# Semaphore counters of the layer pipeline (bank fills, layer 0, x2, spread, g, z1/z2) rebased by one, on all five engine programs

A Trainium2 kernel in raw Bass, reviewed for correctness before it was run.

## The reference

~~~python
import numpy as np
import jax
import jax.numpy as jnp
def _softmax(x, axis=-1):
    return jax.nn.softmax(x, axis=axis)
def _gelu(x):
    return jax.nn.gelu(x, approximate=True)
def _silu(x):
    return jax.nn.silu(x)
def _sigmoid(x):
    return jax.nn.sigmoid(x)
def _layernorm(x, axis=-1, eps=1e-05):
    m = jnp.mean(x, axis=axis, keepdims=True)
    v = jnp.var(x, axis=axis, keepdims=True)
    return (x - m) / jnp.sqrt(v + eps)
def _scatter_add(tgt, idx, src, axis=0):
    return tgt.at[idx].add(src)
def _segment_sum(src, seg, n):
    return jax.ops.segment_sum(src, seg, n)
kernel_name = 'mk_dlrm_tower_d1_rec_r8_26ed45'
def setup_inputs(seed: int=0):
    np.random.seed(seed)
    _w = jnp.asarray
    def _rec_inputs():
        import jax
        import jax.numpy as jnp
        _tk = jax.random.key(seed)
        dense_ctx = jax.random.normal(jax.random.fold_in(_tk, 190), (512, 16), jnp.float32)
        ids = jnp.stack([jax.random.randint(jax.random.fold_in(_tk, 200 + f), (512,), 0, v, jnp.int32) for f, v in enumerate([1000, 125000, 1250, 125000, 1250, 125000, 12500, 1000, 1000, 12500, 125000, 1000, 1000, 12500, 125000, 12500, 125000, 12500, 12500, 125000, 1000, 1000, 12500, 1250, 1000, 12500, 1250, 1000, 125000, 1250, 125000, 1250, 125000, 12500, 1250, 1250, 1250, 125000, 1250])], axis=1)
        tbl_0 = 0.05 * jax.random.normal(jax.random.fold_in(_tk, 500 + 0), (1000, 16), jnp.float32)
        tbl_1 = 0.05 * jax.random.normal(jax.random.fold_in(_tk, 500 + 1), (125000, 16), jnp.float32)
        tbl_2 = 0.05 * jax.random.normal(jax.random.fold_in(_tk, 500 + 2), (1250, 16), jnp.float32)
        tbl_3 = 0.05 * jax.random.normal(jax.random.fold_in(_tk, 500 + 3), (125000, 16), jnp.float32)
        tbl_4 = 0.05 * jax.random.normal(jax.random.fold_in(_tk, 500 + 4), (1250, 16), jnp.float32)
        tbl_5 = 0.05 * jax.random.normal(jax.random.fold_in(_tk, 500 + 5), (125000, 16), jnp.float32)
        tbl_6 = 0.05 * jax.random.normal(jax.random.fold_in(_tk, 500 + 6), (12500, 16), jnp.float32)
        tbl_7 = 0.05 * jax.random.normal(jax.random.fold_in(_tk, 500 + 7), (1000, 16), jnp.float32)
        tbl_8 = 0.05 * jax.random.normal(jax.random.fold_in(_tk, 500 + 8), (1000, 16), jnp.float32)
        tbl_9 = 0.05 * jax.random.normal(jax.random.fold_in(_tk, 500 + 9), (12500, 16), jnp.float32)
        tbl_10 = 0.05 * jax.random.normal(jax.random.fold_in(_tk, 500 + 10), (125000, 16), jnp.float32)
        tbl_11 = 0.05 * jax.random.normal(jax.random.fold_in(_tk, 500 + 11), (1000, 16), jnp.float32)
        tbl_12 = 0.05 * jax.random.normal(jax.random.fold_in(_tk, 500 + 12), (1000, 16), jnp.float32)
        tbl_13 = 0.05 * jax.random.normal(jax.random.fold_in(_tk, 500 + 13), (12500, 16), jnp.float32)
        tbl_14 = 0.05 * jax.random.normal(jax.random.fold_in(_tk, 500 + 14), (125000, 16), jnp.float32)
        tbl_15 = 0.05 * jax.random.normal(jax.random.fold_in(_tk, 500 + 15), (12500, 16), jnp.float32)
        tbl_16 = 0.05 * jax.random.normal(jax.random.fold_in(_tk, 500 + 16), (125000, 16), jnp.float32)
        tbl_17 = 0.05 * jax.random.normal(jax.random.fold_in(_tk, 500 + 17), (12500, 16), jnp.float32)
        tbl_18 = 0.05 * jax.random.normal(jax.random.fold_in(_tk, 500 + 18), (12500, 16), jnp.float32)
        tbl_19 = 0.05 * jax.random.normal(jax.random.fold_in(_tk, 500 + 19), (125000, 16), jnp.float32)
        tbl_20 = 0.05 * jax.random.normal(jax.random.fold_in(_tk, 500 + 20), (1000, 16), jnp.float32)
        tbl_21 = 0.05 * jax.random.normal(jax.random.fold_in(_tk, 500 + 21), (1000, 16), jnp.float32)
        tbl_22 = 0.05 * jax.random.normal(jax.random.fold_in(_tk, 500 + 22), (12500, 16), jnp.float32)
        tbl_23 = 0.05 * jax.random.normal(jax.random.fold_in(_tk, 500 + 23), (1250, 16), jnp.float32)
        tbl_24 = 0.05 * jax.random.normal(jax.random.fold_in(_tk, 500 + 24), (1000, 16), jnp.float32)
        tbl_25 = 0.05 * jax.random.normal(jax.random.fold_in(_tk, 500 + 25), (12500, 16), jnp.float32)
        tbl_26 = 0.05 * jax.random.normal(jax.random.fold_in(_tk, 500 + 26), (1250, 16), jnp.float32)
        tbl_27 = 0.05 * jax.random.normal(jax.random.fold_in(_tk, 500 + 27), (1000, 16), jnp.float32)
        tbl_28 = 0.05 * jax.random.normal(jax.random.fold_in(_tk, 500 + 28), (125000, 16), jnp.float32)
        tbl_29 = 0.05 * jax.random.normal(jax.random.fold_in(_tk, 500 + 29), (1250, 16), jnp.float32)
        tbl_30 = 0.05 * jax.random.normal(jax.random.fold_in(_tk, 500 + 30), (125000, 16), jnp.float32)
        tbl_31 = 0.05 * jax.random.normal(jax.random.fold_in(_tk, 500 + 31), (1250, 16), jnp.float32)
        tbl_32 = 0.05 * jax.random.normal(jax.random.fold_in(_tk, 500 + 32), (125000, 16), jnp.float32)
        tbl_33 = 0.05 * jax.random.normal(jax.random.fold_in(_tk, 500 + 33), (12500, 16), jnp.float32)
        tbl_34 = 0.05 * jax.random.normal(jax.random.fold_in(_tk, 500 + 34), (1250, 16), jnp.float32)
        tbl_35 = 0.05 * jax.random.normal(jax.random.fold_in(_tk, 500 + 35), (1250, 16), jnp.float32)
        tbl_36 = 0.05 * jax.random.normal(jax.random.fold_in(_tk, 500 + 36), (1250, 16), jnp.float32)
        tbl_37 = 0.05 * jax.random.normal(jax.random.fold_in(_tk, 500 + 37), (125000, 16), jnp.float32)
        tbl_38 = 0.05 * jax.random.normal(jax.random.fold_in(_tk, 500 + 38), (1250, 16), jnp.float32)
        _rk = jax.random.fold_in(_tk, 7)
        W_top1 = 0.0606339 * jax.random.normal(jax.random.fold_in(_tk, 801), (272, 512), jnp.float32)
        W_top2 = 0.0441942 * jax.random.normal(jax.random.fold_in(_tk, 802), (512, 256), jnp.float32)
        W_top3 = 0.0625 * jax.random.normal(jax.random.fold_in(_tk, 803), (256, 1), jnp.float32)
        b_top1 = jnp.zeros((512,), jnp.float32)
        b_top2 = jnp.zeros((256,), jnp.float32)
        return (dense_ctx, ids, tbl_0, tbl_1, tbl_2, tbl_3, tbl_4, tbl_5, tbl_6, tbl_7, tbl_8, tbl_9, tbl_10, tbl_11, tbl_12, tbl_13, tbl_14, tbl_15, tbl_16, tbl_17, tbl_18, tbl_19, tbl_20, tbl_21, tbl_22, tbl_23, tbl_24, tbl_25, tbl_26, tbl_27, tbl_28, tbl_29, tbl_30, tbl_31, tbl_32, tbl_33, tbl_34, tbl_35, tbl_36, tbl_37, tbl_38, W_top1, b_top1, W_top2, b_top2, W_top3)
    dense_ctx, ids, tbl_0, tbl_1, tbl_2, tbl_3, tbl_4, tbl_5, tbl_6, tbl_7, tbl_8, tbl_9, tbl_10, tbl_11, tbl_12, tbl_13, tbl_14, tbl_15, tbl_16, tbl_17, tbl_18, tbl_19, tbl_20, tbl_21, tbl_22, tbl_23, tbl_24, tbl_25, tbl_26, tbl_27, tbl_28, tbl_29, tbl_30, tbl_31, tbl_32, tbl_33, tbl_34, tbl_35, tbl_36, tbl_37, tbl_38, W_top1, b_top1, W_top2, b_top2, W_top3 = _rec_inputs()
    def _L0_rec_setup():
        import jax, jax.numpy as jnp
        import numpy as np
        F0 = 39
        CIN_SIZES = [128, 128, 128]
        B, D = (512, 16)
        def _cin_forward(x, weights, biases):
            x0 = x
            xk = x
            fields = [F0] + CIN_SIZES
            outs = []
            for idx, s in enumerate(CIN_SIZES):
                fk = fields[idx]
                w = weights[idx].reshape(F0, fk, s)
                out = jnp.einsum('bid,bjd,ijs->bsd', x0, xk, w) + biases[idx][None, :, None]
                outs.append(out)
                xk = out
            res = jnp.concatenate(outs[1:], axis=1)
            return jnp.sum(res, axis=-1)
        key = jax.random.key(seed)
        ks = jax.random.split(key, 7)
        fields = [F0] + CIN_SIZES
        inp = {'x': jax.random.normal(ks[0], (B, F0, D), dtype=jnp.float32)}
        for i, s in enumerate(CIN_SIZES):
            m = fields[i] * F0
            inp[f'w{i}'] = jax.random.normal(ks[1 + 2 * i], (m, s), dtype=jnp.float32) * (2.0 / (m + s)) ** 0.5
            inp[f'b{i}'] = jax.random.normal(ks[2 + 2 * i], (s,), dtype=jnp.float32) * 0.02
        return inp
    _L0_rec_all = _L0_rec_setup()
    _L0_rec_in = {k: v for k, v in _L0_rec_all.items() if k in ('w0', 'b0', 'w1', 'b1', 'w2', 'b2')}
    del _L0_rec_all
    return {'dense_ctx': dense_ctx, 'ids': ids, 'tbl_0': tbl_0, 'tbl_1': tbl_1, 'tbl_2': tbl_2, 'tbl_3': tbl_3, 'tbl_4': tbl_4, 'tbl_5': tbl_5, 'tbl_6': tbl_6, 'tbl_7': tbl_7, 'tbl_8': tbl_8, 'tbl_9': tbl_9, 'tbl_10': tbl_10, 'tbl_11': tbl_11, 'tbl_12': tbl_12, 'tbl_13': tbl_13, 'tbl_14': tbl_14, 'tbl_15': tbl_15, 'tbl_16': tbl_16, 'tbl_17': tbl_17, 'tbl_18': tbl_18, 'tbl_19': tbl_19, 'tbl_20': tbl_20, 'tbl_21': tbl_21, 'tbl_22': tbl_22, 'tbl_23': tbl_23, 'tbl_24': tbl_24, 'tbl_25': tbl_25, 'tbl_26': tbl_26, 'tbl_27': tbl_27, 'tbl_28': tbl_28, 'tbl_29': tbl_29, 'tbl_30': tbl_30, 'tbl_31': tbl_31, 'tbl_32': tbl_32, 'tbl_33': tbl_33, 'tbl_34': tbl_34, 'tbl_35': tbl_35, 'tbl_36': tbl_36, 'tbl_37': tbl_37, 'tbl_38': tbl_38, 'W_top1': W_top1, 'b_top1': b_top1, 'W_top2': W_top2, 'b_top2': b_top2, 'W_top3': W_top3, 'L0_rec_w0': _L0_rec_in['w0'], 'L0_rec_b0': _L0_rec_in['b0'], 'L0_rec_w1': _L0_rec_in['w1'], 'L0_rec_b1': _L0_rec_in['b1'], 'L0_rec_w2': _L0_rec_in['w2'], 'L0_rec_b2': _L0_rec_in['b2']}
def reference(dense_ctx, ids, tbl_0, tbl_1, tbl_2, tbl_3, tbl_4, tbl_5, tbl_6, tbl_7, tbl_8, tbl_9, tbl_10, tbl_11, tbl_12, tbl_13, tbl_14, tbl_15, tbl_16, tbl_17, tbl_18, tbl_19, tbl_20, tbl_21, tbl_22, tbl_23, tbl_24, tbl_25, tbl_26, tbl_27, tbl_28, tbl_29, tbl_30, tbl_31, tbl_32, tbl_33, tbl_34, tbl_35, tbl_36, tbl_37, tbl_38, W_top1, b_top1, W_top2, b_top2, W_top3, L0_rec_w0, L0_rec_b0, L0_rec_w1, L0_rec_b1, L0_rec_w2, L0_rec_b2):
    import jax
    import jax.numpy as jnp
    def _L0_rec_ref(x, w0, b0, w1, b1, w2, b2):
        import jax, jax.numpy as jnp
        import numpy as np
        F0 = 39
        CIN_SIZES = [128, 128, 128]
        B, D = (512, 16)
        def _cin_forward(x, weights, biases):
            x0 = x
            xk = x
            fields = [F0] + CIN_SIZES
            outs = []
            for idx, s in enumerate(CIN_SIZES):
                fk = fields[idx]
                w = weights[idx].reshape(F0, fk, s)
                out = jnp.einsum('bid,bjd,ijs->bsd', x0, xk, w) + biases[idx][None, :, None]
                outs.append(out)
                xk = out
            res = jnp.concatenate(outs[1:], axis=1)
            return jnp.sum(res, axis=-1)
        return _cin_forward(x, [w0, w1, w2], [b0, b1, b2])
    e = jnp.stack([tbl_0[ids[:, 0]], tbl_1[ids[:, 1]], tbl_2[ids[:, 2]], tbl_3[ids[:, 3]], tbl_4[ids[:, 4]], tbl_5[ids[:, 5]], tbl_6[ids[:, 6]], tbl_7[ids[:, 7]], tbl_8[ids[:, 8]], tbl_9[ids[:, 9]], tbl_10[ids[:, 10]], tbl_11[ids[:, 11]], tbl_12[ids[:, 12]], tbl_13[ids[:, 13]], tbl_14[ids[:, 14]], tbl_15[ids[:, 15]], tbl_16[ids[:, 16]], tbl_17[ids[:, 17]], tbl_18[ids[:, 18]], tbl_19[ids[:, 19]], tbl_20[ids[:, 20]], tbl_21[ids[:, 21]], tbl_22[ids[:, 22]], tbl_23[ids[:, 23]], tbl_24[ids[:, 24]], tbl_25[ids[:, 25]], tbl_26[ids[:, 26]], tbl_27[ids[:, 27]], tbl_28[ids[:, 28]], tbl_29[ids[:, 29]], tbl_30[ids[:, 30]], tbl_31[ids[:, 31]], tbl_32[ids[:, 32]], tbl_33[ids[:, 33]], tbl_34[ids[:, 34]], tbl_35[ids[:, 35]], tbl_36[ids[:, 36]], tbl_37[ids[:, 37]], tbl_38[ids[:, 38]]], axis=1)
    z = _L0_rec_ref(e, L0_rec_w0, L0_rec_b0, L0_rec_w1, L0_rec_b1, L0_rec_w2, L0_rec_b2)
    z = z.reshape(z.shape[0], -1)
    h = jnp.concatenate([z, dense_ctx], axis=1)
    h = jnp.maximum(h @ W_top1 + b_top1, 0.0)
    h = jnp.maximum(h @ W_top2 + b_top2, 0.0)
    y = h @ W_top3
    return y
_drawn_inputs = setup_inputs
def setup_inputs(seed=0):
    import zlib
    import numpy as np
    out = dict(_drawn_inputs(seed))
    spreads = {'b_top1': (0.0, 0.8), 'b_top2': (0.0, 0.639)}
    factors = {'tbl_0': 8.0,
     'tbl_1': 8.0,
     'tbl_2': 8.0,
     'tbl_3': 8.0,
     'tbl_4': 8.0,
     'tbl_5': 8.0,
     'tbl_6': 8.0,
     'tbl_7': 8.0,
     'tbl_8': 8.0,
     'tbl_9': 8.0,
     'tbl_10': 8.0,
     'tbl_11': 8.0,
     'tbl_12': 8.0,
     'tbl_13': 8.0,
     'tbl_14': 8.0,
     'tbl_15': 8.0,
     'tbl_16': 8.0,
     'tbl_17': 8.0,
     'tbl_18': 8.0,
     'tbl_19': 8.0,
     'tbl_20': 8.0,
     'tbl_21': 8.0,
     'tbl_22': 8.0,
     'tbl_23': 8.0,
     'tbl_24': 8.0,
     'tbl_25': 8.0,
     'tbl_26': 8.0,
     'tbl_27': 8.0,
     'tbl_28': 8.0,
     'tbl_29': 8.0,
     'tbl_30': 8.0,
     'tbl_31': 8.0,
     'tbl_32': 8.0,
     'tbl_33': 8.0,
     'tbl_34': 8.0,
     'tbl_35': 8.0,
     'tbl_36': 8.0,
     'tbl_37': 8.0,
     'tbl_38': 8.0,
     'L0_rec_w0': 8.0,
     'L0_rec_b0': 3.158,
     'L0_rec_w1': 3.452,
     'L0_rec_w2': 2.911,
     'dense_ctx': 3.344,
     'L0_rec_b1': 3.634,
     'L0_rec_b2': 3.942}
    for name, (base, spread) in spreads.items():
        noise = np.random.default_rng([zlib.crc32(name.encode()), seed]).standard_normal(out[name].shape)
        drawn = base * np.exp(spread * noise) if base else spread * noise
        out[name] = jnp.asarray(drawn.astype(out[name].dtype))
    for name, factor in factors.items():
        out[name] = (out[name] * factor).astype(out[name].dtype)
    return out
~~~

## The kernel before

This version passed the check below.

~~~python
from contextlib import ExitStack
import numpy as np
import concourse.bass as bass
import concourse.mybir as mybir
F32 = mybir.dt.float32
F32R = mybir.dt.float32r
I32 = mybir.dt.int32
ALU = mybir.AluOpType
ACT = mybir.ActivationFunctionType
P = 128
FIELDS = 39
D = 16
ROWS = 512
S = 128
BLOCK_ROWS = P
BLOCKS = ROWS // BLOCK_ROWS
BLOCK_TOKENS = BLOCK_ROWS * D
TILE = P
TILE_ROWS = TILE // D
TILES = BLOCK_TOKENS // TILE
GROUP_TILES = 4
GROUP = GROUP_TILES * TILE
GROUPS = TILES // GROUP_TILES
SHIFTS = (FIELDS + 1) // 2
CHUNK_SHIFTS = 3
CHUNK_ROWS = CHUNK_SHIFTS * FIELDS
FULL_CHUNKS = (SHIFTS - 2) // CHUNK_SHIFTS
CHUNKS = FULL_CHUNKS + 1
LAST_ROWS = 2 * FIELDS
SCRATCH_ROWS = FIELDS + SHIFTS - 1
BANK_FIELDS = 4
BANKS = (FIELDS + BANK_FIELDS - 1) // BANK_FIELDS
RING = BANKS // 2
HALF = BANKS // 2
G_COLS = (FIELDS + 1) * TILE_ROWS
TOP1, TOP2 = 512, 256
CTX = 16
GATHERS_A_TILE = 4
TURN_TILE = 11
ROUND_D = 4
ROUNDS = D // ROUND_D
SPLITS = 4
SPLIT_COLS = FIELDS * S // SPLITS
VSTEPS = HALF * BANK_FIELDS
STEPS = HALF + 1
LOAD_DMAS = 7
STORE_DMAS = 2
def fields_of(bank):
    return range(BANK_FIELDS * bank, min(BANK_FIELDS * (bank + 1), FIELDS))
def dlrm_tower(nc, a, out):
    ctx = ExitStack()
    with ctx:
        def sb(name, shape, dt=F32):
            return ctx.enter_context(nc.sbuf_tensor(name, shape, dt))
        def pb(name):
            return ctx.enter_context(nc.psum_tensor(name, [P, 512], F32))
        def sem(name):
            return ctx.enter_context(nc.semaphore(name))
        ident = sb("ident", [P, P])
        ids_all = sb("ids_all", [P, BLOCKS * FIELDS], I32)
        ids_block = sb("ids_block", [P, FIELDS], I32)
        w0_pair = sb("w0_pair", [CHUNK_ROWS, CHUNKS, S])
        w0_swap = sb("w0_swap", [CHUNK_ROWS, CHUNKS, S])
        w1_high = sb("w1_high", [P, FIELDS * S], F32R)
        w1_low = sb("w1_low", [P, FIELDS * S], F32R)
        w2 = sb("w2", [P, FIELDS * S])
        w_top1 = sb("w_top1", [P, 2, TOP1])
        w_top1c = sb("w_top1c", [CTX, TOP1])
        w_top2 = sb("w_top2", [P, TOP1 // P, TOP2])
        w_top3 = sb("w_top3", [P, TOP2 // P])
        b0 = sb("b0", [P, 1])
        b1_row = sb("b1_row", [P, S])
        b2 = sb("b2", [P, 1])
        b2_sum = sb("b2_sum", [P, 1])
        b_top1 = sb("b_top1", [P, TOP1 // P])
        b_top2 = sb("b_top2", [P, TOP2 // P])
        ctx_t = sb("ctx_t", [CTX, ROWS])
        row_mask = sb("row_mask", [P, TILE_ROWS])
        emb = sb("emb", [P, FIELDS * D])
        x0_fields = sb("x0_fields", [FIELDS, BLOCK_TOKENS])
        x0_tokens = sb("x0_tokens", [P, TILES, FIELDS])
        scratch = nc.dram_tensor("x0_scratch", (SCRATCH_ROWS, BLOCK_TOKENS), F32, kind="Internal").ap()
        pairs = [sb(f"pairs{n}", [CHUNK_ROWS, CHUNKS, GROUP]) for n in range(2)]
        firsts = [sb(f"firsts{n}", [CHUNK_ROWS, GROUP]) for n in range(2)]
        x1_high = [sb(f"x1_high{n}", [P, GROUP], F32R) for n in range(2)]
        x1_low = [sb(f"x1_low{n}", [P, GROUP], F32R) for n in range(2)]
        vec_sum = [[sb(f"vec_sum{n}{m}", [P, S]) for m in range(2)] for n in range(2)]
        scaled = [sb(f"scaled{n}", [P, BANK_FIELDS * S]) for n in range(HALF)]
        pool_sum = sb("pool_sum", [P, BANK_FIELDS * S])
        pool_fold = sb("pool_fold", [P, 2 * S])
        pool_out = sb("pool_out", [P, S])
        x2 = sb("x2", [P, S])
        spread = [sb(f"spread{n}", [P, G_COLS]) for n in range(2)]
        g_block = sb("g_block", [P, FIELDS + 1, BLOCK_ROWS])
        z1 = sb("z1", [P, ROWS])
        z2 = sb("z2", [P, ROWS])
        h1 = sb("h1", [P, TOP1 // P, ROWS])
        h2 = sb("h2", [P, TOP2 // P, ROWS])
        y_sb = sb("y_sb", [1, ROWS])
        warm = sb("warm", [P, 1])
        bank = [pb(f"bank{n}") for n in range(RING)]
        x1_ps = pb("x1_ps")
        turn_ps = pb("turn_ps")
        g_ps = pb("g_ps")
        z2_cols = g_ps[:, G_COLS:G_COLS + BLOCK_ROWS]
        s_ids = sem("ids_loaded")
        s_early = sem("early_weights_loaded")
        s_w1 = sem("w1_loaded")
        s_late = sem("late_weights_loaded")
        s_w2 = sem("w2_loaded")
        s_gather = sem("gathered")
        s_store = sem("x0_stored")
        s_load = [sem(f"operands_loaded{n}") for n in range(2)]
        s_out = sem("out_stored")
        s_idsb = sem("ids_block_ready")
        s_w0 = sem("w0_summed")
        s_w1h = sem("w1_high_ready")
        s_w1l = sem("w1_low_ready")
        s_b2 = sem("b2_summed")
        s_mask = sem("spread_masks_ready")
        s_turned = sem("fields_in_psum")
        s_fields = sem("x0_fields_ready")
        s_tturned = sem("tokens_in_psum")
        s_tokens = sem("x0_tokens_ready")
        s_prod = sem("products_ready")
        s_l0 = sem("layer0_done")
        s_x1h = sem("x1_high_ready")
        s_x1l = sem("x1_low_ready")
        s_y = sem("bank_filled")
        s_vstep = sem("vector_steps")
        s_abank = sem("scalar_bank_scaled")
        s_pstep = sem("pool_steps")
        s_comb = sem("halves_summed")
        s_x2 = sem("x2_ready")
        s_spread = sem("spread_ready")
        s_g = sem("g_in_psum")
        s_gsb = sem("g_block_written")
        s_z2 = sem("z2_in_psum")
        s_z = sem("z_written")
        s_z1 = sem("z1_written")
        s_m1 = sem("top1_in_psum")
        s_h1 = sem("h1_ready")
        s_m2 = sem("top2_in_psum")
        s_h2 = sem("h2_ready")
        s_m3 = sem("top3_in_psum")
        s_ysb = sem("y_ready")
        EARLY, LATE = 6, 10
        tables = [a[f"tbl_{f}"] for f in range(FIELDS)]
        emb_v = emb[:, :].rearrange("p (f d) -> p f d", d=D)
        x0_by_d = x0_fields[:, :].rearrange("f (b d) -> f d b", d=D)
        block = ctx.enter_context(nc.Block())
        def blocks(eng, body):
            with eng.Fori(0, BLOCKS - 1) as n:
                body(n, True)
            body(BLOCKS - 1, False)
        @block.sync
        def _(sp):
            sp.dma_start(ids_all[:, :], a["ids"]).then_inc(s_ids, 16)
            sp.dma_start(ident[:, :], a["ident"]).then_inc(s_early, 16)
            sp.dma_start(w0_pair[:, 0:FULL_CHUNKS, :], a["w0_pair"]).then_inc(s_early, 16)
            sp.dma_start(w0_swap[:, 0:FULL_CHUNKS, :], a["w0_swap"]).then_inc(s_early, 16)
            sp.dma_start(w0_pair[0:LAST_ROWS, FULL_CHUNKS, :], a["w0_pair_last"]).then_inc(s_early, 16)
            sp.dma_start(w0_swap[0:FIELDS, FULL_CHUNKS, :], a["w0_swap_last"]).then_inc(s_early, 16)
            sp.dma_start(b0[:, :], a["b0"]).then_inc(s_early, 16)
            sp.dma_start(w2[:, :], a["w1"]).then_inc(s_w1, 16)
            sp.dma_start(b1_row[:, :], a["b1"].to_broadcast([P, S])).then_inc(s_late, 16)
            sp.dma_start(b2[:, :], a["b2"]).then_inc(s_late, 16)
            sp.dma_start(row_mask[:, :], a["row_mask"]).then_inc(s_late, 16)
            sp.dma_start(w_top1[:, :, :], a["w_top1"]).then_inc(s_late, 16)
            sp.dma_start(w_top1c[:, :], a["w_top1c"]).then_inc(s_late, 16)
            sp.dma_start(w_top2[:, :, :], a["w_top2"]).then_inc(s_late, 16)
            sp.dma_start(w_top3[:, :], a["w_top3"]).then_inc(s_late, 16)
            sp.dma_start(b_top1[:, :], a["b_top1"]).then_inc(s_late, 16)
            sp.dma_start(b_top2[:, :], a["b_top2"]).then_inc(s_late, 16)
            sp.dma_start(ctx_t[:, :], a["ctx_t"]).then_inc(s_late, 16)
            def load_group(g):
                cols = slice(GROUP * g, GROUP * (g + 1))
                for c in range(CHUNK_SHIFTS):
                    rows = slice(FIELDS * c, FIELDS * (c + 1))
                    sp.dma_start(firsts[g % 2][rows, :], scratch[0:FIELDS, cols]).then_inc(s_load[g % 2], 16)
                    n = CHUNKS if c == 0 else FULL_CHUNKS
                    src = bass.AP(scratch.tensor, (c + 1) * BLOCK_TOKENS + GROUP * g,
                                  [[BLOCK_TOKENS, FIELDS], [CHUNK_SHIFTS * BLOCK_TOKENS, n], [1, GROUP]])
                    sp.dma_start(pairs[g % 2][rows, 0:n, :], src).then_inc(s_load[g % 2], 16)
                sp.dma_start(pairs[g % 2][FIELDS:LAST_ROWS, FULL_CHUNKS, :],
                             scratch[0:FIELDS, cols]).then_inc(s_load[g % 2], 16)
            def store_block(n):
                sp.wait_ge(s_fields, n * 4 + 4)
                sp.dma_start(scratch[0:FIELDS, :], x0_fields[:, :]).then_inc(s_store, 16)
                sp.dma_start(scratch[FIELDS:SCRATCH_ROWS, :],
                             x0_fields[0:SCRATCH_ROWS - FIELDS, :]).then_inc(s_store, 16)
            def first_group(n):
                sp.wait_ge(s_store, n * (16 * STORE_DMAS) + 16 * STORE_DMAS)
                load_group(0)
            store_block(0)
            first_group(0)
            sp.wait_ge(s_w1l, 4)
            sp.dma_start(w2[:, :], a["w2"]).then_inc(s_w2, 16)
            def body(n, more):
                for g in range(1, GROUPS):
                    sp.wait_ge(s_l0, n * GROUPS + (g - 1))
                    load_group(g)
                if more:
                    for buf in range(2):
                        sp.wait_ge(s_load[buf], (n + 1) * (16 * LOAD_DMAS * GROUPS // 2))
                    store_block(n + 1)
                    sp.wait_ge(s_l0, n * GROUPS + (GROUPS - 1))
                    first_group(n + 1)
            blocks(sp, body)
            sp.wait_ge(s_ysb, 1)
            sp.dma_start(out, y_sb[:, :]).then_inc(s_out, 16)
            sp.wait_ge(s_out, 16)
        @block.gpsimd
        def _(pool):
            pool.wait_ge(s_ids, 16)
            def take_ids(n):
                nc.gpsimd.tensor_copy(ids_block[:, :], ids_all[:, bass.ds(n * FIELDS, FIELDS)])\
                    .then_inc(s_idsb, 1)
            def gather(f):
                nc.gpsimd.indirect_dma_start(
                    emb[:, f * D:(f + 1) * D], None, tables[f],
                    bass.IndirectOffsetOnAxis(ap=ids_block[:, f:f + 1], axis=0)).then_inc(s_gather, 16)
            take_ids(0)
            pool.wait_ge(s_idsb, 1)
            for f in range(FIELDS):
                gather(f)
            nc.gpsimd.memset(pool_sum[:, :], 0.0).then_inc(s_pstep, STEPS)
            def sums(n, t):
                u = n * TILES + t
                done = u * STEPS + STEPS
                for q in range(1, HALF):
                    w = len(fields_of(2 * q + 1)) * S
                    pool.wait_ge(s_abank, u * HALF + (HALF + q + 1))
                    pool.wait_ge(s_pstep, done + (q - 1))
                    nc.gpsimd.tensor_tensor(pool_sum[:, 0:w], (scaled[0] if q == 1 else pool_sum)[:, 0:w],
                                            scaled[q][:, 0:w], ALU.add).then_inc(s_pstep, 1)
                pool.wait_ge(s_pstep, done + (HALF - 1))
                nc.gpsimd.tensor_tensor(pool_fold[:, :], pool_sum[:, 0:2 * S], pool_sum[:, 2 * S:4 * S],
                                        ALU.add).then_inc(s_pstep, 1)
                pool.wait_ge(s_pstep, done + HALF)
                pool.wait_ge(s_x2, u + 1)
                nc.gpsimd.tensor_tensor(pool_out[:, :], pool_fold[:, 0:S], pool_fold[:, S:2 * S],
                                        ALU.add).then_inc(s_pstep, 1)
            def body(n, more):
                if more:
                    pool.wait_ge(s_gather, (n + 1) * (16 * FIELDS))
                    take_ids(n + 1)
                for t in range(TILES):
                    if more and t == 0:
                        pool.wait_ge(s_idsb, n + 2)
                        pool.wait_ge(s_turned, (n + 1) * ROUNDS)
                    sums(n, t)
                    if more and t * GATHERS_A_TILE < FIELDS:
                        for f in range(t * GATHERS_A_TILE, min((t + 1) * GATHERS_A_TILE, FIELDS)):
                            gather(f)
            blocks(pool, body)
        @block.tensor
        def _(pe):
            def turn_fields(n, r):
                ps = turn_ps if r % 2 == 0 else x1_ps
                for c in range(ROUND_D):
                    mm = nc.tensor.transpose(ps[0:FIELDS, P * c:P * (c + 1)],
                                             emb_v[:, :, ROUND_D * r + c], ident[:, :])
                mm.then_inc(s_turned, 1)
            def turn_tokens(n, h):
                for c in range(TILES // 2):
                    t = h * (TILES // 2) + c
                    mm = nc.tensor.transpose(turn_ps[:, FIELDS * c:FIELDS * (c + 1)],
                                             x0_fields[:, TILE * t:TILE * (t + 1)],
                                             ident[0:FIELDS, 0:FIELDS])
                mm.then_inc(s_tturned, 1)
            def layer0(n, g):
                q = n * GROUPS + g
                pe.wait_ge(s_prod, q + 1)
                for c in range(CHUNKS):
                    k = CHUNK_ROWS if c < FULL_CHUNKS else LAST_ROWS
                    mm = nc.tensor.matmul(x1_ps[:, :], w0_pair[0:k, c, :], pairs[g % 2][0:k, c, :],
                                          start=(c == 0), stop=(c == CHUNKS - 1))
                mm.then_inc(s_l0, 1)
            def layer1(n, t):
                u = n * TILES + t
                if t % GROUP_TILES == 0:
                    q = n * GROUPS + t // GROUP_TILES
                    pe.wait_ge(s_x1h, q + 1)
                    pe.wait_ge(s_x1l, q + 1)
                g = t // GROUP_TILES
                cols = slice(TILE * (t % GROUP_TILES), TILE * (t % GROUP_TILES + 1))
                high, low = x1_high[g % 2][:, cols], x1_low[g % 2][:, cols]
                for k in range(BANKS):
                    before, back = (k - RING, 0) if k >= RING else (k + RING, 1)
                    if before % 2 == 0:
                        pe.wait_ge(s_vstep, u * VSTEPS + VSTEPS * (1 - back)
                                   + BANK_FIELDS * (before // 2 + 1))
                    else:
                        pe.wait_ge(s_abank, u * HALF + HALF * (1 - back) + (before // 2 + 1))
                    w = len(fields_of(k)) * S
                    ws = slice(BANK_FIELDS * S * k, BANK_FIELDS * S * k + w)
                    ps = bank[k % RING][:, 0:w]
                    nc.tensor.matmul(ps, high, w1_high[:, ws], start=True, stop=False)
                    nc.tensor.matmul(ps, high, w1_low[:, ws], start=False, stop=False)
                    nc.tensor.matmul(ps, low, w1_high[:, ws], start=False, stop=True).then_inc(s_y, 1)
            def sum_coordinates(n, t):
                u = n * TILES + t
                pe.wait_ge(s_x2, u + 2)
                pe.wait_ge(s_spread, u + 1)
                pe.wait_ge(s_gsb, u)
                nc.tensor.matmul(g_ps[:, 0:G_COLS], x2[:, :], spread[t % 2][:, :],
                                 start=True, stop=True).then_inc(s_g, 1)
            def layer2(n):
                pe.wait_ge(s_gsb, (n + 1) * TILES)
                pe.wait_ge(s_z, n)
                pe.wait_ge(s_w2, 16)
                for i in range(FIELDS):
                    mm = nc.tensor.matmul(z2_cols, w2[:, S * i:S * (i + 1)], g_block[:, i, :],
                                          start=(i == 0), stop=(i == FIELDS - 1))
                mm.then_inc(s_z2, 1)
            pe.wait_ge(s_early, 16 * EARLY)
            pe.wait_ge(s_gather, 16 * FIELDS)
            for r in range(ROUNDS):
                if r >= 2:
                    pe.wait_ge(s_fields, r - 1)
                turn_fields(0, r)
            pe.wait_ge(s_fields, ROUNDS)
            turn_tokens(0, 0)
            pe.wait_ge(s_w0, 2)
            layer0(0, 0)
            pe.wait_ge(s_w1h, SPLITS)
            pe.wait_ge(s_w1l, SPLITS)
            def body(n, more):
                for t in range(TILES):
                    layer1(n, t)
                    if t == 1:
                        pe.wait_ge(s_tokens, n * 2 + 1)
                    if more and t == TURN_TILE:
                        pe.wait_ge(s_gather, (n + 2) * (16 * FIELDS))
                        pe.wait_ge(s_tokens, n * 2 + 2)
                        pe.wait_ge(s_x1l, (n + 1) * GROUPS)
                    if more and t == TURN_TILE + 1:
                        pe.wait_ge(s_fields, (n + 1) * ROUNDS + 2)
                    if more and t == TURN_TILE + 2:
                        pe.wait_ge(s_fields, (n + 2) * ROUNDS)
                    if t >= 1:
                        sum_coordinates(n, t - 1)
                    if t == 1:
                        turn_tokens(n, 1)
                    g = t // GROUP_TILES
                    if t % GROUP_TILES == 2 and g + 1 < GROUPS:
                        pe.wait_ge(s_x1l, n * GROUPS + (g + 1))
                        if g == 0:
                            pe.wait_ge(s_x1h, n * GROUPS + (g + 1))
                        layer0(n, g + 1)
                    if more and t == TURN_TILE:
                        turn_fields(n + 1, 0)
                        turn_fields(n + 1, 1)
                    if more and t == TURN_TILE + 1:
                        turn_fields(n + 1, 2)
                        turn_fields(n + 1, 3)
                    if more and t == TURN_TILE + 2:
                        turn_tokens(n + 1, 0)
                if more:
                    layer0(n + 1, 0)
                sum_coordinates(n, TILES - 1)
                layer2(n)
            blocks(pe, body)
            pe.wait_ge(s_late, 16 * LATE)
            pe.wait_ge(s_z1, BLOCKS)
            pe.wait_ge(s_z, BLOCKS)
            for m in range(TOP1 // P):
                ms = slice(P * m, P * (m + 1))
                nc.tensor.matmul(bank[m][:, :], w_top1c[:, ms], ctx_t[:, :], start=True, stop=False)
                nc.tensor.matmul(bank[m][:, :], w_top1[:, 0, ms], z1[:, :], start=False, stop=False)
                nc.tensor.matmul(bank[m][:, :], w_top1[:, 1, ms], z2[:, :], start=False,
                                 stop=True).then_inc(s_m1, 1)
            for c in range(TOP1 // P):
                pe.wait_ge(s_h1, c + 1)
                for m in range(TOP2 // P):
                    mm = nc.tensor.matmul((bank[4], x1_ps)[m][:, :], w_top2[:, c, P * m:P * (m + 1)],
                                          h1[:, c, :], start=(c == 0), stop=(c == TOP1 // P - 1))
                    if c == TOP1 // P - 1:
                        mm.then_inc(s_m2, 1)
            for c in range(TOP2 // P):
                pe.wait_ge(s_h2, c + 1)
                mm = nc.tensor.matmul(turn_ps[0:1, :], w_top3[:, c:c + 1], h2[:, c, :],
                                      start=(c == 0), stop=(c == TOP2 // P - 1))
            mm.then_inc(s_m3, 1)
        @block.scalar
        def _(act):
            act.wait_ge(s_w1, 16)
            for c in range(SPLITS):
                cs = slice(SPLIT_COLS * c, SPLIT_COLS * (c + 1))
                nc.scalar.copy(w1_high[:, cs], w2[:, cs]).then_inc(s_w1h, 1)
            act.wait_ge(s_late, 16 * LATE)
            nc.scalar.mul(b2_sum[:, :], b2[:, :], float(D)).then_inc(s_b2, 1)
            def take_fields(n, r):
                act.wait_ge(s_turned, n * ROUNDS + (r + 1))
                ps = turn_ps if r % 2 == 0 else x1_ps
                nc.scalar.copy(x0_by_d[:, ROUND_D * r:ROUND_D * (r + 1), :],
                               ps[0:FIELDS, :].rearrange("f (d b) -> f d b", b=P)).then_inc(s_fields, 1)
            def take_tokens(n, h):
                act.wait_ge(s_tturned, n * 2 + (h + 1))
                nc.scalar.copy(x0_tokens[:, h * (TILES // 2):(h + 1) * (TILES // 2), :],
                               turn_ps[:, 0:FIELDS * (TILES // 2)].rearrange("p (t f) -> p t f", f=FIELDS))\
                    .then_inc(s_tokens, 1)
            def take_x1_high(n, g):
                act.wait_ge(s_l0, n * GROUPS + (g + 1))
                nc.scalar.activation(x1_high[g % 2][:, :], x1_ps[:, :], ACT.Identity, bias=b0[:, 0:1])\
                    .then_inc(s_x1h, 1)
            def scale_banks(n, t):
                u = n * TILES + t
                for q in range(HALF):
                    k = 2 * q + 1
                    act.wait_ge(s_y, u * BANKS + (k + 1))
                    act.wait_ge(s_pstep, u * STEPS + max(q, 1))
                    for r, i in enumerate(fields_of(k)):
                        ins = nc.scalar.activation(scaled[q][:, S * r:S * (r + 1)],
                                                   bank[k % RING][:, S * r:S * (r + 1)], ACT.Copy,
                                                   scale=x0_tokens[:, t, i:i + 1])
                    ins.then_inc(s_abank, 1)
            def take_g(n, t):
                u = n * TILES + t
                act.wait_ge(s_g, u + 1)
                if t == 0:
                    act.wait_ge(s_z2, n)
                    act.wait_ge(s_z1, n)
                nc.scalar.copy(g_block[:, :, TILE_ROWS * t:TILE_ROWS * (t + 1)],
                               g_ps[:, 0:G_COLS].rearrange("p (i b) -> p i b", b=TILE_ROWS))\
                    .then_inc(s_gsb, 1)
            nc.scalar.copy(warm[:, :], b2[:, :]).then_inc(s_abank, HALF)
            for r in range(ROUNDS):
                take_fields(0, r)
            take_tokens(0, 0)
            act.wait_ge(s_early, 16 * EARLY)
            take_x1_high(0, 0)
            act.wait_ge(s_tokens, 1)
            def body(n, more):
                for t in range(TILES):
                    if t == TILES // 2:
                        act.wait_ge(s_tokens, n * 2 + 2)
                    scale_banks(n, t)
                    if t >= 1:
                        take_g(n, t - 1)
                    if t == 1:
                        act.wait_ge(s_spread, n * TILES)
                        act.wait_ge(s_abank, n * (TILES * HALF) + HALF)
                        take_tokens(n, 1)
                    g = t // GROUP_TILES
                    if t % GROUP_TILES == 2 and g + 1 < GROUPS:
                        act.wait_ge(s_y, n * (BANKS * TILES) + g * BANKS * GROUP_TILES)
                        take_x1_high(n, g + 1)
                    if more and t == TURN_TILE:
                        act.wait_ge(s_store, (n + 1) * (16 * STORE_DMAS))
                        act.wait_ge(s_tturned, n * 2 + 2)
                        take_fields(n + 1, 0)
                        take_fields(n + 1, 1)
                    if more and t == TURN_TILE + 1:
                        take_fields(n + 1, 2)
                        take_fields(n + 1, 3)
                    if more and t == TURN_TILE + 2:
                        act.wait_ge(s_spread, n * TILES + TILES // 2)
                        act.wait_ge(s_abank, n * (TILES * HALF) + HALF * (TILES // 2 + 1))
                        take_tokens(n + 1, 0)
                if more:
                    act.wait_ge(s_y, n * (BANKS * TILES) + (GROUPS - 1) * BANKS * GROUP_TILES)
                    take_x1_high(n + 1, 0)
                take_g(n, TILES - 1)
                act.wait_ge(s_gsb, (n + 1) * TILES)
                nc.scalar.copy(z1[:, bass.ds(n * BLOCK_ROWS, BLOCK_ROWS)], g_block[:, FIELDS, :])\
                    .then_inc(s_z1, 1)
                act.wait_ge(s_z2, n + 1)
                nc.scalar.activation(z2[:, bass.ds(n * BLOCK_ROWS, BLOCK_ROWS)], z2_cols, ACT.Identity,
                                     bias=b2_sum[:, 0:1]).then_inc(s_z, 1)
                if more:
                    act.wait_ge(s_tokens, n * 2 + 3)
            act.wait_ge(s_b2, 1)
            blocks(act, body)
            for m in range(TOP1 // P):
                act.wait_ge(s_m1, m + 1)
                nc.scalar.activation(h1[:, m, :], bank[m][:, :], ACT.Relu, bias=b_top1[:, m:m + 1])\
                    .then_inc(s_h1, 1)
            for m in range(TOP2 // P):
                act.wait_ge(s_m2, m + 1)
                nc.scalar.activation(h2[:, m, :], (bank[4], x1_ps)[m][:, :], ACT.Relu,
                                     bias=b_top2[:, m:m + 1]).then_inc(s_h2, 1)
            act.wait_ge(s_m3, 1)
            nc.scalar.copy(y_sb[:, :], turn_ps[0:1, :]).then_inc(s_ysb, 1)
        @block.vector
        def _(dve):
            nc.vector.memset(vec_sum[0][0][:, :], 0.0).then_inc(s_vstep, VSTEPS)
            nc.vector.memset(x2[:, :], 0.0).then_inc(s_x2, 1)
            dve.wait_ge(s_early, 16 * EARLY)
            nc.vector.tensor_tensor(w0_pair[:, 0:FULL_CHUNKS, :], w0_pair[:, 0:FULL_CHUNKS, :],
                                    w0_swap[:, 0:FULL_CHUNKS, :], ALU.add).then_inc(s_w0, 1)
            nc.vector.tensor_tensor(w0_pair[0:FIELDS, FULL_CHUNKS, :], w0_pair[0:FIELDS, FULL_CHUNKS, :],
                                    w0_swap[0:FIELDS, FULL_CHUNKS, :], ALU.add).then_inc(s_w0, 1)
            for c in range(SPLITS):
                cs = slice(SPLIT_COLS * c, SPLIT_COLS * (c + 1))
                dve.wait_ge(s_w1h, c + 1)
                nc.vector.tensor_tensor(w1_low[:, cs], w2[:, cs], w1_high[:, cs], ALU.subtract)\
                    .then_inc(s_w1l, 1)
            dve.wait_ge(s_late, 16 * LATE)
            for n in range(2):
                nc.vector.tensor_copy(spread[n][:, FIELDS * TILE_ROWS:G_COLS], row_mask[:, :])\
                    .then_inc(s_mask, 1)
            def products(n, g):
                dve.wait_ge(s_load[g % 2], n * (16 * LOAD_DMAS * GROUPS // 2) + 16 * LOAD_DMAS * (g // 2 + 1))
                p, f = pairs[g % 2], firsts[g % 2]
                nc.vector.tensor_tensor(p[:, 0:FULL_CHUNKS, :], p[:, 0:FULL_CHUNKS, :],
                                        f[:, None, :].to_broadcast([CHUNK_ROWS, FULL_CHUNKS, GROUP]),
                                        ALU.mult)
                nc.vector.tensor_tensor(p[0:LAST_ROWS, FULL_CHUNKS, :], p[0:LAST_ROWS, FULL_CHUNKS, :],
                                        f[0:LAST_ROWS, :], ALU.mult).then_inc(s_prod, 1)
            def take_x1_low(n, g):
                dve.wait_ge(s_x1h, n * GROUPS + (g + 1))
                nc.vector.scalar_tensor_tensor(x1_low[g % 2][:, :], x1_ps[:, :], b0[:, 0:1],
                                               x1_high[g % 2][:, :], ALU.add, ALU.subtract)\
                    .then_inc(s_x1l, 1)
            def halves(n, t):
                u = n * TILES + t
                v = vec_sum[t % 2]
                dve.wait_ge(s_vstep, u * VSTEPS + 2 * VSTEPS)
                nc.vector.tensor_tensor(v[0][:, :], v[0][:, :], v[1][:, :], ALU.add).then_inc(s_comb, 1)
                dve.wait_ge(s_comb, u + 1)
                dve.wait_ge(s_pstep, u * STEPS + 2 * STEPS)
                dve.wait_ge(s_g, u)
                nc.vector.tensor_tensor(x2[:, :], v[0][:, :], pool_out[:, :], ALU.add).then_inc(s_x2, 1)
            def sum_banks(n, t):
                u = n * TILES + t
                v = vec_sum[t % 2]
                step = 0
                for q in range(HALF):
                    k = 2 * q
                    dve.wait_ge(s_y, u * BANKS + (k + 1))
                    if q == 0:
                        dve.wait_ge(s_x2, u)
                    for r, i in enumerate(fields_of(k)):
                        block_ps = bank[k % RING][:, S * r:S * (r + 1)]
                        x0_i = x0_tokens[:, t, i:i + 1]
                        if step >= 2:
                            dve.wait_ge(s_vstep, u * VSTEPS + (VSTEPS + step - 1))
                        if step == 1:
                            ins = nc.vector.tensor_scalar(v[1][:, :], block_ps, x0_i, None, ALU.mult)
                        else:
                            ins = nc.vector.scalar_tensor_tensor(
                                v[step % 2][:, :], block_ps, x0_i,
                                b1_row[:, :] if step == 0 else v[step % 2][:, :], ALU.mult, ALU.add)
                        ins.then_inc(s_vstep, 1)
                        step += 1
                    if q == 1 and t >= 1:
                        halves(n, t - 1)
            def spread_rows(n, t):
                u = n * TILES + t
                dve.wait_ge(s_g, u if t == 0 else u - 1)
                dve.wait_ge(s_mask, 2)
                nc.vector.tensor_tensor(
                    spread[t % 2][:, 0:FIELDS * TILE_ROWS].rearrange("p (i b) -> p i b", b=TILE_ROWS),
                    x0_tokens[:, t, :, None].to_broadcast([P, FIELDS, TILE_ROWS]),
                    row_mask[:, None, :].to_broadcast([P, FIELDS, TILE_ROWS]), ALU.mult)\
                    .then_inc(s_spread, 1)
            products(0, 0)
            take_x1_low(0, 0)
            def body(n, more):
                for t in range(TILES):
                    if t == 0:
                        dve.wait_ge(s_tokens, n * 2 + 1)
                    if t == TILES // 2:
                        dve.wait_ge(s_tokens, n * 2 + 2)
                    sum_banks(n, t)
                    g = t // GROUP_TILES
                    spread_rows(n, t)
                    if t % GROUP_TILES == 1 and g + 1 < GROUPS:
                        products(n, g + 1)
                    if t % GROUP_TILES == 2 and g + 1 < GROUPS:
                        take_x1_low(n, g + 1)
                    if more and t == TILES - 2:
                        products(n + 1, 0)
                halves(n, TILES - 1)
                if more:
                    take_x1_low(n + 1, 0)
            blocks(dve, body)
_OUT = ("y", (ROWS, 1), F32)
def kernel(**inputs):
    import concourse.bacc as _bacc
    from concourse.bass_utils import run_bass_kernel_spmd as _run
    w0 = np.asarray(inputs["L0_rec_w0"]).reshape(FIELDS, FIELDS, S)
    def pair_rows(shift, swapped):
        i = np.arange(FIELDS)
        j = (i + shift) % FIELDS
        return w0[j, i] if swapped else w0[i, j]
    def chunks(swapped):
        return np.stack([np.concatenate([pair_rows(CHUNK_SHIFTS * c + r + 1, swapped)
                                         for r in range(CHUNK_SHIFTS)]) for c in range(FULL_CHUNKS)], axis=1)
    arrays = {f"tbl_{f}": inputs[f"tbl_{f}"] for f in range(FIELDS)}
    arrays["ids"] = np.asarray(inputs["ids"]).reshape(BLOCKS, P, FIELDS).transpose(1, 0, 2).reshape(P, -1)
    arrays["ident"] = np.eye(P, dtype=np.float32)
    arrays["row_mask"] = np.kron(np.eye(TILE_ROWS, dtype=np.float32), np.ones((D, 1), np.float32))
    arrays["w0_pair"], arrays["w0_swap"] = chunks(False), chunks(True)
    arrays["w0_pair_last"] = np.concatenate([pair_rows(SHIFTS - 1, False), pair_rows(0, False)])
    arrays["w0_swap_last"] = pair_rows(SHIFTS - 1, True)
    for w in ("w1", "w2"):
        arrays[w] = np.asarray(inputs[f"L0_rec_{w}"]).reshape(FIELDS, P, S).transpose(1, 0, 2).reshape(P, -1)
    arrays["b0"] = np.asarray(inputs["L0_rec_b0"]).reshape(P, 1)
    arrays["b1"] = np.asarray(inputs["L0_rec_b1"]).reshape(1, S)
    arrays["b2"] = np.asarray(inputs["L0_rec_b2"]).reshape(P, 1)
    top1 = np.asarray(inputs["W_top1"])
    arrays["w_top1"] = top1[0:2 * P].reshape(2, P, TOP1).transpose(1, 0, 2)
    arrays["w_top1c"] = top1[2 * P:]
    arrays["w_top2"] = np.asarray(inputs["W_top2"]).reshape(TOP1 // P, P, TOP2).transpose(1, 0, 2)
    arrays["w_top3"] = np.asarray(inputs["W_top3"]).reshape(TOP2 // P, P).T
    arrays["b_top1"] = np.asarray(inputs["b_top1"]).reshape(TOP1 // P, P).T
    arrays["b_top2"] = np.asarray(inputs["b_top2"]).reshape(TOP2 // P, P).T
    arrays["ctx_t"] = np.asarray(inputs["dense_ctx"]).T
    arrays = {k: np.ascontiguousarray(v) for k, v in arrays.items()}
    nc = _bacc.Bacc("TRN2", target_bir_lowering=False, num_devices=1)
    a = {k: nc.dram_tensor(f"in_{k}", v.shape, mybir.dt.from_np(v.dtype), kind="ExternalInput").ap()
         for k, v in arrays.items()}
    name, shape, dt = _OUT
    out = nc.dram_tensor(name, shape, dt, kind="ExternalOutput").ap()
    dlrm_tower(nc, a, out.rearrange("b a -> a b"))
    r = _run(nc, [{f"in_{k}": v for k, v in arrays.items()}], core_ids=[0])
    return r.results[0][name]
~~~

## The change

Nine semaphores are given a starting value one higher than before, so that no `wait_ge` in the rolled block loop ever asks for a threshold of zero. PE adds one to `s_y, s_g, s_l0, s_z2`, ACT adds one to `s_gsb, s_z, s_z1`, DVE adds one to `s_spread`, and the first `x2` memset adds two to `s_x2` instead of one. Every wait on these counters rises by one to match. The dataflow, the buffers and the arithmetic stay as they were.

~~~diff
--- before.py
+++ after.py
@@ -197,15 +197,15 @@
             sp.wait_ge(s_w1l, 4)
             sp.dma_start(w2[:, :], a["w2"]).then_inc(s_w2, 16)
             def body(n, more):
                 for g in range(1, GROUPS):
-                    sp.wait_ge(s_l0, n * GROUPS + (g - 1))
+                    sp.wait_ge(s_l0, n * GROUPS + (g - 1) + 1)
                     load_group(g)
                 if more:
                     for buf in range(2):
                         sp.wait_ge(s_load[buf], (n + 1) * (16 * LOAD_DMAS * GROUPS // 2))
                     store_block(n + 1)
-                    sp.wait_ge(s_l0, n * GROUPS + (GROUPS - 1))
+                    sp.wait_ge(s_l0, n * GROUPS + (GROUPS - 1) + 1)
                     first_group(n + 1)
             blocks(sp, body)
             sp.wait_ge(s_ysb, 1)
             sp.dma_start(out, y_sb[:, :]).then_inc(s_out, 16)
@@ -237,9 +237,9 @@
                 pool.wait_ge(s_pstep, done + (HALF - 1))
                 nc.gpsimd.tensor_tensor(pool_fold[:, :], pool_sum[:, 0:2 * S], pool_sum[:, 2 * S:4 * S],
                                         ALU.add).then_inc(s_pstep, 1)
                 pool.wait_ge(s_pstep, done + HALF)
-                pool.wait_ge(s_x2, u + 1)
+                pool.wait_ge(s_x2, u + 1 + 1)
                 nc.gpsimd.tensor_tensor(pool_out[:, :], pool_fold[:, 0:S], pool_fold[:, S:2 * S],
                                         ALU.add).then_inc(s_pstep, 1)
             def body(n, more):
                 if more:
@@ -300,21 +300,23 @@
                     nc.tensor.matmul(ps, high, w1_low[:, ws], start=False, stop=False)
                     nc.tensor.matmul(ps, low, w1_high[:, ws], start=False, stop=True).then_inc(s_y, 1)
             def sum_coordinates(n, t):
                 u = n * TILES + t
-                pe.wait_ge(s_x2, u + 2)
-                pe.wait_ge(s_spread, u + 1)
-                pe.wait_ge(s_gsb, u)
+                pe.wait_ge(s_x2, u + 2 + 1)
+                pe.wait_ge(s_spread, u + 1 + 1)
+                pe.wait_ge(s_gsb, u + 1)
                 nc.tensor.matmul(g_ps[:, 0:G_COLS], x2[:, :], spread[t % 2][:, :],
                                  start=True, stop=True).then_inc(s_g, 1)
             def layer2(n):
-                pe.wait_ge(s_gsb, (n + 1) * TILES)
-                pe.wait_ge(s_z, n)
+                pe.wait_ge(s_gsb, (n + 1) * TILES + 1)
+                pe.wait_ge(s_z, n + 1)
                 pe.wait_ge(s_w2, 16)
                 for i in range(FIELDS):
                     mm = nc.tensor.matmul(z2_cols, w2[:, S * i:S * (i + 1)], g_block[:, i, :],
                                           start=(i == 0), stop=(i == FIELDS - 1))
                 mm.then_inc(s_z2, 1)
+            for s in (s_y, s_g, s_l0, s_z2):
+                pe.sem_inc(s, 1)
             pe.wait_ge(s_early, 16 * EARLY)
             pe.wait_ge(s_gather, 16 * FIELDS)
             for r in range(ROUNDS):
                 if r >= 2:
@@ -362,10 +364,10 @@
                 sum_coordinates(n, TILES - 1)
                 layer2(n)
             blocks(pe, body)
             pe.wait_ge(s_late, 16 * LATE)
-            pe.wait_ge(s_z1, BLOCKS)
-            pe.wait_ge(s_z, BLOCKS)
+            pe.wait_ge(s_z1, BLOCKS + 1)
+            pe.wait_ge(s_z, BLOCKS + 1)
             for m in range(TOP1 // P):
                 ms = slice(P * m, P * (m + 1))
                 nc.tensor.matmul(bank[m][:, :], w_top1c[:, ms], ctx_t[:, :], start=True, stop=False)
                 nc.tensor.matmul(bank[m][:, :], w_top1[:, 0, ms], z1[:, :], start=False, stop=False)
@@ -401,31 +403,33 @@
                 nc.scalar.copy(x0_tokens[:, h * (TILES // 2):(h + 1) * (TILES // 2), :],
                                turn_ps[:, 0:FIELDS * (TILES // 2)].rearrange("p (t f) -> p t f", f=FIELDS))\
                     .then_inc(s_tokens, 1)
             def take_x1_high(n, g):
-                act.wait_ge(s_l0, n * GROUPS + (g + 1))
+                act.wait_ge(s_l0, n * GROUPS + (g + 1) + 1)
                 nc.scalar.activation(x1_high[g % 2][:, :], x1_ps[:, :], ACT.Identity, bias=b0[:, 0:1])\
                     .then_inc(s_x1h, 1)
             def scale_banks(n, t):
                 u = n * TILES + t
                 for q in range(HALF):
                     k = 2 * q + 1
-                    act.wait_ge(s_y, u * BANKS + (k + 1))
+                    act.wait_ge(s_y, u * BANKS + (k + 1) + 1)
                     act.wait_ge(s_pstep, u * STEPS + max(q, 1))
                     for r, i in enumerate(fields_of(k)):
                         ins = nc.scalar.activation(scaled[q][:, S * r:S * (r + 1)],
                                                    bank[k % RING][:, S * r:S * (r + 1)], ACT.Copy,
                                                    scale=x0_tokens[:, t, i:i + 1])
                     ins.then_inc(s_abank, 1)
             def take_g(n, t):
                 u = n * TILES + t
-                act.wait_ge(s_g, u + 1)
+                act.wait_ge(s_g, u + 1 + 1)
                 if t == 0:
-                    act.wait_ge(s_z2, n)
-                    act.wait_ge(s_z1, n)
+                    act.wait_ge(s_z2, n + 1)
+                    act.wait_ge(s_z1, n + 1)
                 nc.scalar.copy(g_block[:, :, TILE_ROWS * t:TILE_ROWS * (t + 1)],
                                g_ps[:, 0:G_COLS].rearrange("p (i b) -> p i b", b=TILE_ROWS))\
                     .then_inc(s_gsb, 1)
+            for s in (s_gsb, s_z, s_z1):
+                act.sem_inc(s, 1)
             nc.scalar.copy(warm[:, :], b2[:, :]).then_inc(s_abank, HALF)
             for r in range(ROUNDS):
                 take_fields(0, r)
             take_tokens(0, 0)
@@ -439,14 +443,14 @@
                     scale_banks(n, t)
                     if t >= 1:
                         take_g(n, t - 1)
                     if t == 1:
-                        act.wait_ge(s_spread, n * TILES)
+                        act.wait_ge(s_spread, n * TILES + 1)
                         act.wait_ge(s_abank, n * (TILES * HALF) + HALF)
                         take_tokens(n, 1)
                     g = t // GROUP_TILES
                     if t % GROUP_TILES == 2 and g + 1 < GROUPS:
-                        act.wait_ge(s_y, n * (BANKS * TILES) + g * BANKS * GROUP_TILES)
+                        act.wait_ge(s_y, n * (BANKS * TILES) + g * BANKS * GROUP_TILES + 1)
                         take_x1_high(n, g + 1)
                     if more and t == TURN_TILE:
                         act.wait_ge(s_store, (n + 1) * (16 * STORE_DMAS))
                         act.wait_ge(s_tturned, n * 2 + 2)
@@ -455,19 +459,19 @@
                     if more and t == TURN_TILE + 1:
                         take_fields(n + 1, 2)
                         take_fields(n + 1, 3)
                     if more and t == TURN_TILE + 2:
-                        act.wait_ge(s_spread, n * TILES + TILES // 2)
+                        act.wait_ge(s_spread, n * TILES + TILES // 2 + 1)
                         act.wait_ge(s_abank, n * (TILES * HALF) + HALF * (TILES // 2 + 1))
                         take_tokens(n + 1, 0)
                 if more:
-                    act.wait_ge(s_y, n * (BANKS * TILES) + (GROUPS - 1) * BANKS * GROUP_TILES)
+                    act.wait_ge(s_y, n * (BANKS * TILES) + (GROUPS - 1) * BANKS * GROUP_TILES + 1)
                     take_x1_high(n + 1, 0)
                 take_g(n, TILES - 1)
-                act.wait_ge(s_gsb, (n + 1) * TILES)
+                act.wait_ge(s_gsb, (n + 1) * TILES + 1)
                 nc.scalar.copy(z1[:, bass.ds(n * BLOCK_ROWS, BLOCK_ROWS)], g_block[:, FIELDS, :])\
                     .then_inc(s_z1, 1)
-                act.wait_ge(s_z2, n + 1)
+                act.wait_ge(s_z2, n + 1 + 1)
                 nc.scalar.activation(z2[:, bass.ds(n * BLOCK_ROWS, BLOCK_ROWS)], z2_cols, ACT.Identity,
                                      bias=b2_sum[:, 0:1]).then_inc(s_z, 1)
                 if more:
                     act.wait_ge(s_tokens, n * 2 + 3)
@@ -484,10 +488,11 @@
             act.wait_ge(s_m3, 1)
             nc.scalar.copy(y_sb[:, :], turn_ps[0:1, :]).then_inc(s_ysb, 1)
         @block.vector
         def _(dve):
+            dve.sem_inc(s_spread, 1)
             nc.vector.memset(vec_sum[0][0][:, :], 0.0).then_inc(s_vstep, VSTEPS)
-            nc.vector.memset(x2[:, :], 0.0).then_inc(s_x2, 1)
+            nc.vector.memset(x2[:, :], 0.0).then_inc(s_x2, 2)
             dve.wait_ge(s_early, 16 * EARLY)
             nc.vector.tensor_tensor(w0_pair[:, 0:FULL_CHUNKS, :], w0_pair[:, 0:FULL_CHUNKS, :],
                                     w0_swap[:, 0:FULL_CHUNKS, :], ALU.add).then_inc(s_w0, 1)
             nc.vector.tensor_tensor(w0_pair[0:FIELDS, FULL_CHUNKS, :], w0_pair[0:FIELDS, FULL_CHUNKS, :],
@@ -520,19 +525,19 @@
                 dve.wait_ge(s_vstep, u * VSTEPS + 2 * VSTEPS)
                 nc.vector.tensor_tensor(v[0][:, :], v[0][:, :], v[1][:, :], ALU.add).then_inc(s_comb, 1)
                 dve.wait_ge(s_comb, u + 1)
                 dve.wait_ge(s_pstep, u * STEPS + 2 * STEPS)
-                dve.wait_ge(s_g, u)
+                dve.wait_ge(s_g, u + 1)
                 nc.vector.tensor_tensor(x2[:, :], v[0][:, :], pool_out[:, :], ALU.add).then_inc(s_x2, 1)
             def sum_banks(n, t):
                 u = n * TILES + t
                 v = vec_sum[t % 2]
                 step = 0
                 for q in range(HALF):
                     k = 2 * q
-                    dve.wait_ge(s_y, u * BANKS + (k + 1))
+                    dve.wait_ge(s_y, u * BANKS + (k + 1) + 1)
                     if q == 0:
-                        dve.wait_ge(s_x2, u)
+                        dve.wait_ge(s_x2, u + 1)
                     for r, i in enumerate(fields_of(k)):
                         block_ps = bank[k % RING][:, S * r:S * (r + 1)]
                         x0_i = x0_tokens[:, t, i:i + 1]
                         if step >= 2:
@@ -548,9 +553,9 @@
                     if q == 1 and t >= 1:
                         halves(n, t - 1)
             def spread_rows(n, t):
                 u = n * TILES + t
-                dve.wait_ge(s_g, u if t == 0 else u - 1)
+                dve.wait_ge(s_g, (u if t == 0 else u - 1) + 1)
                 dve.wait_ge(s_mask, 2)
                 nc.vector.tensor_tensor(
                     spread[t % 2][:, 0:FIELDS * TILE_ROWS].rearrange("p (i b) -> p i b", b=TILE_ROWS),
                     x0_tokens[:, t, :, None].to_broadcast([P, FIELDS, TILE_ROWS]),
~~~

## The check

The check is the build for the chip, then a run in the instruction-level simulator with its race detector on. The run must end, and the outputs must be finite and agree with the reference within bounds. The ways it can end:

A. it passes
B. a data race: two accesses to the same memory (SBUF, PSUM or DRAM) that nothing orders, a PSUM bank conflict among them
C. a semaphore race: a wait that different increments can meet, or an increment or clear that is not ordered with a wait and can change what the wait sees
D. deadlock or hang: instructions wait on each other for ever, whether the build finds the cycle, the simulator stops, or the run times out
E. NaN or inf turns up in an output or on the way
F. wrong values: finite, but they differ from the reference by more than the check allows
G. a read of memory that was never written or still holds another tile's data, or an access out of bounds
H. the build refuses the kernel: no space, an operand or instruction that the hardware rules do not allow, or a check of the builder such as low-precision accumulation
I. the chip stops the program with an error

## The review, before the run

**Highest risk: a wait that did not move, or moved without its base.** An unshifted wait would fire one event early and open a data race. A shifted wait without a base would hang. Every wait on the nine counters was checked.

- `s_l0`: two SP waits and `take_x1_high`, all +1. The last is 3*4+4+1 = 17, against 1+16 increments.
- `s_y`: `scale_banks`, `sum_banks` and the two ACT guards before `take_x1_high`, all +1. The largest is 63*10+10+1 = 641, against 1+640.
- `s_g`: `take_g`, `halves`, `spread_rows`, all +1. `take_g` at u=63 needs 65, against 1+64.
- `s_z2`: `n + 1` in `take_g` and `n + 1 + 1` before the z2 activation. The last is 5, against 1+4.
- `s_gsb`: `sum_coordinates`, `layer2` and the z1 copy. The last is 65, against 1+64.
- `s_z`, `s_z1`: `layer2` and `take_g` use `n + 1`, and the tail uses `BLOCKS + 1` = 5, against 1+4.
- `s_spread`: one PE wait and two ACT waits, all +1. The last is 65, against 1+64.
- `s_x2`: Pool `u + 1 + 1`, PE `u + 2 + 1`, DVE `u + 1`. The base is `.then_inc(s_x2, 2)`. PE at u=63 needs 66, against 2+64. Pool at u=63 needs 65, which `halves` for u=62 supplies.

No wait on these names was left at its old threshold. Each wait is therefore met by the same producer instruction as before, in the `Fori` trips n = 0..2 and in the unrolled n = 3. The base increments stand outside `body`, so they run once and not once per trip.

**Start-up deadlock.** Waits that used to be for 0 are now for 1, so each needs its base issued without depending on the waiter.
- PE's four increments come before its first wait, and `dve.sem_inc(s_spread, 1)` is DVE's first instruction.
- ACT's three follow only `s_w1` and `s_late`, which are input DMAs with no dependence on PE or DVE.
- DVE's own `dve.wait_ge(s_x2, u + 1)` at u=0 needs 1, and its earlier memset gives 2 on completion.
- `take_g` at n=0 needs `s_z1` ≥ 1, which ACT has already issued itself.
- SP's first `s_l0` wait is 1, supplied by PE at its start.
- No cycle was found.

**Semaphore race.** This is the place that deserves the least trust: a bare `sem_inc` is a sequencer-side increment mixed with completion increments on one semaphore.
- The Trainium skill's PSUM page warns that a sequencer increment does not signal completion of earlier engine work. Here nothing uses it that way, because it is only a constant base.
- Each semaphore still has one producing engine, and the base precedes that engine's real producers in program order. PE's first counted matmul also stands behind `s_early`, `s_gather`, `s_prod` and others. ACT's first `take_g` and DVE's first `spread_rows` come much later.
- The increments thus form one chain, and no threshold can be met by two alternative sets.
- `s_x2` jumping 0 to 2 on one memset leaves a wait for 1 or 2 pointing at that same memset.

**Data races.** The waits that were 0 ordered nothing before, and now order only against the base. All non-zero waits keep their producer. The `x1_ps`, `turn_ps`, `g_ps`, `pool_out`, `x2`, `spread` and `pairs` hand-offs are unchanged from the version that passed.

**Build.** No tile, semaphore or shape is added. The expressions stay affine in `n`, so register demand hardly changes. `sem_inc` on the PE, ACT and DVE handles is new in this file, so a builder refusal is a small residual risk. An increment of 2 from a memset is ordinary, since `s_vstep` already takes `VSTEPS` from one.

**Numerics, NaN, uninitialised reads.** No compute instruction or operand changed.

Chances: A 90%, B 1.5%, C 3%, D 2%, E 0.3%, F 0.5%, G 0.4%, H 2%, I 0.3%.

Forecast: A.

## The result

The version passed the check.

## Which parts matter

Each of these was run through the same check:

- the change without its part at lines 304 to 317 (from `pe.wait_ge(s_x2, u + 2)`) of the kernel before: deadlocked ("DeadlockException: Deadlock detected! / simulate(): machine quiescent with 7 timeline(s) still parked — deadlock: /   core 0 I-103: parked on SemWait { wait: SyncWait { sync_type: semaphore, id: 121, ant_name: Some("layer0_done"), wait_mode: sem_ge_reg, wait_value: None, wait_reg: Some("SP_tmp_100") }, receive_overhead_ns: 0 }")
- the change without its part at lines 448 to 469 (from `act.wait_ge(s_y, n * (BANKS * TILES) + g * BANKS * GROUP_TILES)`) of the kernel before: failed with a data race ("RaceCondition: Single-core race (core 0) / READ(g_block) without proper synchronization with prior op WRITE(g_block) which is Activation instruction #342, but this READ is only synchronized with Activation instructions through #340. / Prior Instruction I-4558 : ACT TensorCopy wait:S[g_in_psum]>=R[Activation_tmp_4555] out=[dt.float32@g_block_set+120:[[5120, 128], [128, 40], [1, 8]]] in=[dt.float32@g_ps_set:[[512, 128], [1, 320]]]  update:S[g_block_written]++1")
- the change without its part at lines 488 to 552 (from `nc.vector.memset(vec_sum[0][0][:, :], 0.0).then_inc(s_vstep, VSTEPS)`) of the kernel before: read memory that it had not written, or went out of bounds ("RuntimeError: Attempt to read data for psum tensor bank0 (id: 1) accessed memory that's uninitialized")

## Why

The change gives nine counters a start value one higher and raises every wait on them by one. It rests on three things: each base is posted exactly once, each wait moves, and no base depends on an instruction that waits for it. All three are visible in the code, and the runs with a part left out show what breaks when base and waits no longer match.

**The PE bases.** `for s in (s_y, s_g, s_l0, s_z2):` / `pe.sem_inc(s, 1)` stand before PE's first wait and outside `body`, so they run once. The part holding them also holds the PE waits in `sum_coordinates` and `layer2`. Without it the run deadlocked.

- In code order, PE issues `layer0(0, 0)` in its prologue, then `layer1(0, 0)`, and `layer0(0, 1)` only at t == 2.
- ACT issues `take_x1_high(0, 0)` in its prologue.
- Without the base, `s_l0` stands at 1 after `layer0(0, 0)`. ACT waits for `n * GROUPS + (g + 1) + 1` = 2.
- The second increment sits in PE behind `layer1(0, 0)`, which waits for `s_x1h` ≥ 1 from that same ACT instruction. That closes the cycle.
- SP passes g = 1, which needs 1, and parks at g = 2, which needs 2. The parked SP wait on `layer0_done` in the message fits this count.

**The ACT waits in the loop body.** `act.wait_ge(s_gsb, (n + 1) * TILES + 1)` separates the last `take_g` from the `z1` copy that reads `g_block[:, FIELDS, :]`. Both run on ACT, but program order is not enough for the detector.

- At the old threshold, the base plus 15 copies satisfies the wait for 16, so the sixteenth copy is uncovered.
- The run without this part raced on `g_block`. The prior write is at `g_block_set+120`, and 120 / `TILE_ROWS` = 15, the last tile.
- The same part moves the wait on `s_z2`. At n = 0 the old threshold would be met by the base alone. No message shows this separately.

**The DVE waits.** `dve.wait_ge(s_y, u * BANKS + (k + 1) + 1)` is 2 at u = 0, k = 0: PE's base and the first bank's matmul. At the old threshold of 1, the base alone lets DVE read `bank0` before any matmul has filled it. The run without the DVE part stopped on an uninitialised read of `bank0`. That part also carries the `s_spread` and `s_x2` bases, whose absence was never reached.

**`s_x2`.** The memset now posts 2. Each `halves` adds 1, so after tile u the counter is u + 3. PE waits for `u + 2 + 1`, Pool for `u + 1 + 1`, and DVE for `u + 1`, each one above its old threshold.

**The last trips.** At u = 63 the waits ask for `s_y` 641, `s_g` 65 and `s_spread` 65. At n = 3 they ask for `s_l0` 17 and `s_gsb` 65. The tail asks for `s_z` and `s_z1` at 5. The supplies are exactly 1 + 640, 1 + 64, 1 + 64, 1 + 16, 1 + 64 and 1 + 4.

**Not run.** Leaving out only the SP waits, the Pool wait or the PE tail waits was not run. By count, an unmoved Pool wait would ask for 2 at u = 1, which the memset already supplies. That wait would then order nothing at u = 1. By the code, DVE's read of `pool_out` would still come first: Pool also waits through `s_abank` for bank 9 of the tile, and PE fills that bank after DVE steps (`s_vstep`) that follow `halves` of the tile before in DVE's program order. An unmoved `pe.wait_ge(s_z, BLOCKS)` would be met with the last `z2` block unwritten.

The evidence does not show that the rebasing was needed for this check, since the earlier version passed with waits for zero.

## On a chip

The Trainium skill's PSUM page says a sequencer-side increment does not signal that earlier engine work is complete; the code uses the new `sem_inc` calls only as constants, so nothing leans on them for completion. Nothing shown runs this version on a chip, so the real timing of PSUM hand-offs between PE, ACT and DVE rests on the simulator's pass and on the waits in the code.

## The review in hindsight

The forecast was right. The deciding step was the inventory by counter, with the last threshold set against the total supply ("641, against 1+640", "66, against 2+64"), together with "The base increments stand outside `body`, so they run once and not once per trip."

The opening risk also named both directions correctly: "An unshifted wait would fire one event early" and "A shifted wait without a base would hang." The runs with a part left out show both. The DVE case surfaced as an uninitialised PSUM read rather than a reported race, because the early wait fell on the first use of `bank0`.

The start-up check covered the right hazard. It listed SP's first `s_l0` wait but did not trace `take_x1_high(0, 0)`, where a missing PE base actually closes the cycle. That trace was not needed for the forecast, since PE posts its bases before its first wait.

The place it trusted least, a bare `sem_inc` mixed with completion increments on one semaphore, was closed by program order and the later waits, and the detector raised nothing there.

## What to carry to other kernels

When a counter's start value changes, list every wait on it across all engine programs and move them together. A wait left behind when its base moves can fire one event early, and a wait without its base can close a cycle. Set the last trip's threshold against the total supply, and check that the base is posted once, outside the loop, ahead of anything that depends on it. Include waits between two instructions of the same engine: the `g_block` race was ACT against ACT.
